# A change to a kernel

A Trainium2 kernel in raw Bass. Each change is traced through the code before it is run; then its result is given, and at the end why.

## The inputs

The reference program's inputs, by name, type and shape:

~~~text
x: float32 [4, 1024, 256]
ctx_1024: float32 [4, 77, 256]
L0_attn_in_proj_w: float32 [768, 256]
L0_attn_in_proj_b: float32 [768]
L0_attn_out_proj_w: float32 [256, 256]
L0_attn_out_proj_b: float32 [256]
L0_xattn_ln_gamma: float32 [256]
L0_xattn_ln_beta: float32 [256]
L0_xattn_w_q: float32 [256, 1024]
L0_xattn_w_kv: float32 [256, 2048]
L0_xattn_w_out: float32 [1024, 256]
L0_xattn_b_out: float32 [256]
L0_xattn_gate: float32 [1]
L0_ffn_w_gate: float32 [768, 256]
L0_ffn_w_up: float32 [768, 256]
L0_ffn_w_down: float32 [256, 768]
L1_attn_decay: float32 [16]
L1_attn_Wq: float32 [256, 256]
L1_attn_Wv: float32 [256, 256]
L1_attn_Wg: float32 [256, 256]
L1_attn_Wo: float32 [256, 256]
L1_attn_ln_gamma: float32 [256]
L1_attn_ln_beta: float32 [256]
L1_ffn_w_gate: float32 [704, 256]
L1_ffn_w_up: float32 [704, 256]
L1_ffn_w_down: float32 [256, 704]
~~~

## The kernel

This version passes the check below. Parts that the changes do not touch are left out, as marked.

~~~python
from contextlib import ExitStack, contextmanager
import concourse.bass as bass
from concourse import mybir
F32 = mybir.dt.float32
BF16 = mybir.dt.bfloat16
I32 = mybir.dt.int32
ALU = mybir.AluOpType
ACT = mybir.ActivationFunctionType
AX = mybir.AxisListType
RMAX = bass.bass_isa.ReduceOp.max
P = 128
B, S, D = 4, 1024, 256
CH = D // P
T = B * S
NT = T // P
TB = S // P
# ... lines 17 to 21 left out
HD0 = D // H0
GH = 4
NG = H0 // GH
ROWS = 6 * HD0
ROWSM = ROWS + 3
KV = 77
# ... lines 28 to 34 left out
    def sem(name):
        held.append(nc.alloc_semaphore(prefix + name))
        return held[-1]
# ... lines 38 to 40 left out
class Steps:
    def __init__(self, engine, sem, per=0, turn=0):
        self.engine, self.sem, self.per, self.base, self.k = engine, sem, per, turn * per, 0
# ... lines 44 to 68 left out
NP, NS, GROUPS = len(PIECES), len(PV_STEPS), B * NG
RUN = 8
def pieces_at(G, k):
    g, at, spread = (G + 1, k + NS - RUN, NS) if k < RUN else (G + 2, k - RUN, NS)
    if g == 1:
        at, spread = k, RUN
# ... lines 75 to 77 left out
def job_at(G, k):
# ... lines 79 to 93 left out
    if g == 2 and b < B - 1:
        return {0: ("v", b + 1, 0), 1: ("v", b + 1, 1), 3: ("v", b + 1, 2), 4: ("v", b + 1, 3), 5: ("qk", b + 1, 2, 0),
                7: ("qk", b + 1, 2, 1), 9: ("qk", b + 1, 3, 0), 10: ("qk", b + 1, 3, 1)}.get(k)
    return None
FIRST_JOBS = ([("x", 0, c, half) for half in range(2) for c in range(CH)] + [("qk", 0, n, half) for n in range(2) for half in range(2)]
              + [("v", 0, i) for i in range(4)] + [("qk", 0, n, half) for n in (2, 3) for half in range(2)] + [("maxima", 0)])
LAST_JOBS = ([("at", B - 1, c, 0) for c in range(CH)] + [("outputs", GROUPS - 1, 1)] + [("at", B - 1, c, 1) for c in range(CH)]
             + [("y", B - 1, i) for i in range(4)])
JOBS = FIRST_JOBS + [j for G in range(GROUPS) for j in [job_at(G, k) for k in range(NS)] if j] + LAST_JOBS
JOB_NO = {job: n for n, job in enumerate(JOBS)}
# ... lines 104 to 108 left out
def kept_by_act(n):
    return sum(job[0] in ("x", "v", "at") for job in JOBS[:n])
def kept_by_dve(n):
    return n - kept_by_act(n)
def stage_constants(nc, env, A):
# ... lines 114 to 134 stand in the diff
                step.then(pool.memset(env.ident[:], 0.0))
                step.then(pool.affine_select(out=env.ident[:], in_=env.ident[:], compare_op=ALU.not_equal, fill=1.0,
                                             base=0, pattern=[[-1, P]], channel_multiplier=1))
                step.then(pool.memset(env.mask_qk[:], 0.0))
                step.then(pool.affine_select(out=env.mask_qk[:], in_=env.mask_qk[:], compare_op=ALU.is_ge, fill=NEG,
                                             base=0, pattern=[[-1, P]], channel_multiplier=1))
                step.then(pool.memset(env.mhalf[:], -0.5))
                step.then(pool.memset(env.eps[:], EPS))
# ... lines 143 to 164 stand in the diff
        sb = lambda n, s, d=F32: ctx.enter_context(nc.sbuf_tensor(n, s, d))
        Qs = sb("Qs", [P, NG, GH, S], BF16)
        Ks = sb("Ks", [P, NG, GH, S], BF16)
        V = sb("V", [P, 2, TB, H0, 32])
        PT = sb("PT", [P, 3, GH, 512])
        part = [sb(f"part{k}", [P, 2, S], BF16) for k in range(3)]
        rest = sb("rest", [P, 2, 512])
        xT = sb("xT", [P, CH, S])
        aT = xT
        at = sb("at", [P, TB, D])
        OT = sb("OT", [P, 512])
        nm = sb("nm", [P, 2, GH, TB])
        nmp = sb("nmp", [P, 3, GH * TB], BF16)
        nmT = sb("nmT", [3 * GH * TB, P], BF16)
        rec = sb("rec", [P, 4, GH])
# ... lines 180 to 183 left out
        shift = sb("shift", [P, TB])
        banks = env.banks
        psO = banks[:, 6, :]
# ... lines 187 to 198 stand in the diff
        nm_split = sem("a_nm_split")
        nm_loaded = sem("a_nm_loaded")
        t_done = sem("a_t_done")
# ... lines 202 to 209 left out
        dstep = sem("a_dstep")
        pstep = sem("a_pstep")
        masked = sem("a_masked")
# ... lines 213 to 218 stand in the diff
            return banks[:, (NP * G + i) % 3, :]
        with nc.Block() as block:
            @block.sync
# ... lines 222 to 242 stand in the diff
                load_stack(0, 1)
                store_parts(0, 2)
                store_parts(0, 3)
# ... lines 246 to 261 left out
            def _(pool):
                step = Steps(pool, pstep)
                def take_bias(b):
# ... lines 265 to 270 stand in the diff
                    pool.wait_ge(dve_kept, kept_by_dve(JOB_NO[("qk", b, n, half)] + 1))
                    cols = slice(512 * half, 512 * half + 512)
                    step.then(pool.tensor_copy(part[1][:, n % 2, cols], rest[:, half, :]))
                    pool.tensor_tensor(part[2][:, n % 2, cols], rest[:, half, :], part[1][:, n % 2, cols], ALU.subtract).then_inc(rest_split, 1)
# ... lines 275 to 285 left out
                pool.memset(V[:, 0, :, :, HD0 + 1:32], 0.0).then_inc(ones_set, 1)
                pool.memset(V[:, 0, :, :, HD0:HD0 + 1], 1.0).then_inc(ones_set, 1)
                for n in (2, 3):
# ... lines 289 to 298 stand in the diff
                    pool.wait_ge(exp_done, GH * K + GH)
                    pool.affine_select(out=PT[:, K % 3, :, 0:P], in_=PT[:, K % 3, :, 0:P], compare_op=ALU.is_ge, fill=0.0, base=0,
                                       pattern=[[0, GH], [1, P]], channel_multiplier=-1).then_inc(masked, 1)
                for G in range(GROUPS):
                    b, g = G // NG, G % NG
                    for k in range(NS):
# ... lines 305 to 307 left out
                        if job and job[0] == "qk":
# ... lines 309 to 315 left out
            def _(act):
                def keep_x(b, c, half):
                    act.wait_ge(job_done, JOB_NO[("x", b, c, half)] + 1)
                    act.activation(xT[:, c, half * 512:half * 512 + 512], banks[:, job_bank(("x", b, c, half)), :], ACT.Copy).then_inc(act_kept, 1)
# ... lines 320 to 329 stand in the diff
                    act.wait_ge(job_done, JOB_NO[("v", b, i)] + 1)
                    act.activation(V[:, b % 2, 2 * i:2 * i + 2, :, 0:HD0], banks[:, job_bank(("v", b, i)), :].rearrange(
                        "p (t h d) -> p t h d", t=2, d=HD0), ACT.Copy).then_inc(act_kept, 1)
                def keep_at(b, c, half):
                    act.wait_ge(job_done, JOB_NO[("at", b, c, half)] + 1)
                    act.activation(aT[:, c, half * 512:half * 512 + 512], banks[:, job_bank(("at", b, c, half)), :],
                                   ACT.Identity, bias=env.b_in[:, 4 + c:5 + c]).then_inc(act_kept, 1)
                def keep(job):
                    if job and job[0] == "x":
                        keep_x(*job[1:])
                    if job and job[0] == "qk":
# ... lines 341 to 343 left out
                    if job and job[0] == "at":
                        keep_at(*job[1:])
                def exponent(G, k, h):
# ... lines 347 to 349 left out
                    act.wait_ge(t_done, GH * K + h + 1)
                    if h == 0 and K >= 3:
                        act.wait_ge(pv_done, K - 2)
                    act.activation(PT[:, K % 3, h, 0:n], scores_at(G, k, h)[:, 0:n], ACT.Exp, scale=HD0 ** -0.5).then_inc(exp_done, 1)
                def normal(b, t):
                    if t == 0:
                        act.wait_ge(rstd_done, b + 1)
                    act.activation(env.X[:, TB * b + t, :], env.X[:, TB * b + t, :], ACT.Identity, scale=rstd[:, t:t + 1],
                                   bias=shift[:, t:t + 1]).then_inc(x_done, 1)
                def place_maxima(G):
                    act.wait_ge(dve_kept, kept_by_dve(JOB_NO[("maxima", G)] + 1))
                    for s in range(3):
                        act.dma_start(Qs[ROWS + s:ROWS + s + 1, G % NG, :, :].rearrange("o h (t q) -> o (h t) q", q=P),
                                      nmT[GH * TB * s:GH * TB * (s + 1), :]).then_inc(nm_loaded, 16)
# ... lines 364 to 381 left out
            def _(dve):
                step = Steps(dve, dstep)
                def split_middle(b, n, half):
# ... lines 385 to 389 left out
                    dve.scalar_tensor_tensor(rest[:, half, :], banks[:, job_bank(("qk", b, n, half)), :], env.b_in[:, m:m + 1],
                                             part[0][:, n % 2, 512 * half:512 * half + 512], ALU.add, ALU.subtract).then_inc(dve_kept, 1)
# ... lines 392 to 411 left out
                def keep_maxima(G):
# ... lines 413 to 415 left out
                    dve.tensor_copy(nmT[:], banks[:, job_bank(("maxima", G)), :].bitcast(BF16)[0:3 * GH * TB, 0:P]).then_inc(dve_kept, 1)
# ... lines 417 to 428 left out
                def add_output(b, i):
# ... lines 430 to 433 left out
                    dve.tensor_tensor(X, banks[:, job_bank(("y", b, i)), :].rearrange("p (t n) -> p t n", t=2), X, ALU.add).then_inc(dve_kept, 1)
# ... lines 435 to 448 left out
                def keep(job):
                    if job and job[0] == "qk":
                        split_middle(*job[1:])
                    if job and job[0] == "maxima":
                        keep_maxima(*job[1:])
                    if job and job[0] == "outputs":
# ... lines 455 to 460 stand in the diff
                    maxima(0, i)
                split_maxima(0)
                keep_maxima(0)
                for G in range(GROUPS):
                    b, g = G // NG, G % NG
# ... lines 466 to 485 left out
            def _(pe):
# ... lines 487 to 529 left out
                def begin(job):
                    if job[0] == "x":
                        turn_x(*job[1:])
                    if job[0] == "qk":
# ... lines 534 to 540 left out
                    if job[0] == "at":
                        turn_at(*job[1:])
                    if job[0] == "y":
                        project_out(*job[1:])
                def all_kept_before(n):
                    pe.wait_ge(act_kept, kept_by_act(n))
                    pe.wait_ge(dve_kept, kept_by_dve(n))
# ... lines 548 to 554 stand in the diff
                    diag = k1 == P * (t + 1)
                    for a, h in enumerate(heads):
                        mm = pe.matmul(o[:, a * stride:a * stride + k1 - k0], Qs[0:ROWS, G % NG, h, t * P:(t + 1) * P],
                                       Ks[0:ROWS, G % NG, h, k0:k1], start=True, stop=True)
# ... lines 559 to 562 left out
                def scores(G, k, h):
                    c, j = PV_STEPS[k]
                    q0, q1 = max(512 * c, P * j), 512 * (c + 1)
                    n = GH * (NS * G + k) + h
# ... lines 567 to 573 left out
                def weigh(G, k):
# ... lines 575 to 579 left out
                    else:
                        pe.wait_ge(exp_done, GH * K + GH)
                    if j == 0 and 2 * G + c > 0:
                        pe.wait_ge(o_kept, 2 * G + c)
                    for h in range(GH):
                        mm = pe.matmul(psO[32 * h:32 * h + 32, q0 - 512 * c:512], V[:, (G // NG) % 2, j, GH * (G % NG) + h, :],
                                       PT[:, K % 3, h, 0:q1 - q0], start=j == 0, stop=j == 4 * c + 3, skip_group_check=True)
                    mm.then_inc(pv_done, 1)
                for n, job in enumerate(FIRST_JOBS[:-1]):
                    if job == ("qk", 0, 0, 0):
                        pe.wait_ge(act_kept, kept_by_act(n))
                    elif n >= 4:
                        pe.wait_ge(act_kept, kept_by_act(n - 3))
                        if kept_by_dve(n - 3) > 0:
                            pe.wait_ge(dve_kept, kept_by_dve(n - 3))
                    begin(job)
                for i in range(NP):
                    piece(0, i)
# ... lines 598 to 605 stand in the diff
                            scores(G, k, h)
                            if h < 2:
                                for p in pieces[h:h + 1]:
                                    piece(*p)
# ... lines 610 to 627 left out
                for i in range(4):
                    if i == 0:
                        pe.wait_ge(exp_done, GH * NS * GROUPS)
# ... lines 631 to 635 left out
def stage_cross_weights(nc, env, A):
    with ExitStack() as ctx:
        sem = ctx.enter_context(semaphores(nc))
        sb = lambda n, s, d=F32: ctx.enter_context(nc.sbuf_tensor(n, s, d))
# ... lines 640 to 652 left out
        loaded, done, tanhed, bo_done, bo_out, vw_in = (sem(n) for n in (
            "w_loaded", "w_done", "w_tanhed", "w_bo_done", "w_bo_out", "w_vw_in"))
        vw_out = [sem(f"w_vw_out{k}") for k in range(4)]
        kept = [sem("w_kept_dve"), sem("w_kept_act")]
        ps = env.banks
# ... lines 658 to 661 left out
        with nc.Block() as block:
            @block.sync
            def _(sp):
                sp.dma_start(cr[:], A["ctx_1024"].rearrange("b k c -> k b c")).then_inc(loaded, 16)
                sp.dma_start(wq, A["L0_xattn_w_q"].rearrange("(c p) n -> p c n", p=P)).then_inc(loaded, 16)
                sp.dma_start(wkv, A["L0_xattn_w_kv"].rearrange("(c p) n -> p c n", p=P)).then_inc(loaded, 16)
                sp.dma_start(wo, A["L0_xattn_w_out"].rearrange("(m p) n -> p m n", p=P)).then_inc(loaded, 16)
                sp.dma_start(gate[:], A["L0_xattn_gate"].partition_broadcast(P)).then_inc(loaded, 16)
                sp.dma_start(bo[:], A["L0_xattn_b_out"].rearrange("(o n) -> o n", o=1)).then_inc(loaded, 16)
                with nc.allow_non_contiguous_dma(reason="a column per partition"):
                    for k, name in enumerate(("L0_xattn_ln_gamma", "L0_xattn_ln_beta")):
                        sp.dma_start(env.x_gb[:, k, :], A[name].rearrange("(c p) -> p c", p=P)).then_inc(loaded, 16)
                sp.wait_ge(loaded, 128)
# ... lines 675 to 677 left out
                for n, (kind, at) in enumerate(JOBS):
                    if kind == "vw":
                        h, b = at
                        k = n - first["vw"]
                        sp.wait_ge(kept[n % 2], n // 2 + 1)
# ... lines 683 to 690 left out
            def keep(engine, copy, parity):
                for n, (kind, at) in enumerate(JOBS):
# ... lines 693 to 712 left out
                    ins.then_inc(kept[parity], 1)
            @block.scalar
            def _(act):
                act.wait_ge(loaded, 128)
                act.activation(tanh_gate[:], gate[:], ACT.Tanh).then_inc(tanhed, 1)
                act.wait_ge(tanhed, 1)
                act.activation(bo[:], bo[:], ACT.Identity, scale=tanh_gate[0:1, :]).then_inc(bo_done, 1)
                keep(act, lambda o, i, s: act.activation(o, i, ACT.Identity, scale=s), 1)
            @block.vector
            def _(dve):
                keep(dve, lambda o, i, s: dve.tensor_scalar(o, i, s, None, ALU.mult), 0)
            @block.tensor
            def _(pe):
                pe.wait_ge(loaded, 128)
                for n, (kind, at) in enumerate(JOBS):
                    if n >= 4:
                        pe.wait_ge(kept[n % 2], n // 2 - 1)
                    if n in first.values():
                        pe.wait_ge(kept[0], (n + 1) // 2)
                        pe.wait_ge(kept[1], n // 2)
# ... lines 733 to 768 left out
def stage_cross_attention(nc, env, A):
    with ExitStack() as ctx:
        sem = ctx.enter_context(semaphores(nc))
        sb = lambda n, s, d=F32: ctx.enter_context(nc.sbuf_tensor(n, s, d))
# ... lines 773 to 797 left out
        with nc.Block() as block:
            @block.vector
            def _(dve):
# ... lines 801 to 820 left out
                def normalise(n, u, k):
# ... lines 822 to 826 left out
                    dve.tensor_tensor(a, a, rec[:, u, h0:h1].unsqueeze(2).broadcast_to((P, h1 - h0, KV)), ALU.mult).then_inc(normed, 1)
# ... lines 828 to 918 left out
            def _(act):
                def exps(n, u):
                    for k, (h0, h1) in enumerate(BANK_HEADS):
# ... lines 922 to 927 left out
                        for h in range(h0, h1):
                            ins = act.activation(Pr[:, u, h * KV:(h + 1) * KV], psS[:, u, k, (h - h0) * KV:(h - h0 + 1) * KV], ACT.Exp,
                                                 bias=nmx[:, u, h:h + 1], accum_out=tot[:, u, h:h + 1])
# ... lines 931 to 1027 left out
class Tail:
    def __init__(self, nc, ctx, sem, env, name, slots, psX, scale=None, turned=True, shifts=False):
        sb = lambda n, s, d=F32: ctx.enter_context(nc.sbuf_tensor(name + n, s, d))
        self.env, self.psX, self.scale, self.slots, self.is_turned = env, psX, scale, slots, turned
        self.place = lambda n: n
# ... lines 1033 to 1078 left out
    def finish_scaled(self, act, n, u, x, r):
        act.wait_ge(self.shifted, 2 * n + 2)
        act.activation(x, r, ACT.Identity, scale=self.rstd[:, u:u + 1], bias=self.shift[:, u:u + 1]).then_inc(self.fin, 1)
# ... lines 1082 to 1102 left out
        sem = ctx.enter_context(semaphores(nc, name))
        sb = lambda n, s, d=F32: ctx.enter_context(nc.sbuf_tensor(name + n, s, d))
# ... lines 1105 to 1108 left out
            def _(dve):
                step = Steps(dve, chain)
                dve.tensor_reduce(most[:], amax, AX.X, ALU.max).then_inc(reduced, 1)
                dve.wait_ge(spread, 1)
                if unit is not None:
                    step.then(dve.tensor_tensor(allmost[:], allmost[:], unit, ALU.mult))
                step.then(dve.tensor_scalar(scale, allmost[:], 1.0 / QMAX, 1e-12, ALU.mult, ALU.max))
                step.then(dve.reciprocal(inv[:], scale))
                if unit is not None:
                    step.then(dve.tensor_tensor(factor, inv[:], unit, ALU.mult))
                else:
                    step.then(dve.tensor_copy(factor, inv[:]))
            @block.gpsimd
            def _(pool):
                pool.wait_ge(reduced, 1)
                pool.partition_all_reduce(allmost[:], most[:], P, RMAX).then_inc(spread, 1)
def stage_ffn0_weights(nc, env, A):
    with ExitStack() as ctx:
        sem = ctx.enter_context(semaphores(nc, "f_"))
        sb = lambda n, s, d=F32: ctx.enter_context(nc.sbuf_tensor(n, s, d))
        loaded = [sem(f"loaded{k}") for k in range(3)]
        quantised, turned, kept = sem("quantised"), sem("turned"), sem("kept")
# ... lines 1131 to 1139 left out
            def _(sp):
                sp.dma_start(Wg, A["L0_ffn_w_gate"].rearrange("(m p) c -> p m c", p=P)).then_inc(loaded[0], 16)
                sp.dma_start(Wu, A["L0_ffn_w_up"].rearrange("(m p) c -> p m c", p=P)).then_inc(loaded[1], 16)
                sp.dma_start(Wd, A["L0_ffn_w_down"].rearrange("(m p) c -> p m c", p=P)).then_inc(loaded[2], 16)
# ... lines 1144 to 1159 left out
            def _(act):
                for n, (_, _, _, dst) in enumerate(turns):
                    if n % 4 == 0:
                        act.wait_ge(turned, n // 4 + 1)
                    ins = act.activation(dst, env.banks[:, n // 4 % 8, (n % 4) * P:(n % 4 + 1) * P], ACT.Copy)
                    if n % 4 == 3:
                        ins.then_inc(kept, 1)
                act.wait_ge(kept, len(turns) // 4)
            @block.tensor
            def _(pe):
                for n, (src, m, c, _) in enumerate(turns):
                    if n % (len(turns) // 3) == 0:
                        pe.wait_ge(quantised, 6 * (n // (len(turns) // 3) + 1))
                    if n % 4 == 0 and n >= 32:
                        pe.wait_ge(kept, n // 4 - 7)
                    mm = pe.transpose(env.banks[:, n // 4 % 8, (n % 4) * P:(n % 4 + 1) * P], src[:, m, c * P:(c + 1) * P], env.ident[:])
                    if n % 4 == 3:
                        mm.then_inc(turned, 1)
def stage_ffn0(nc, env, A):
    with ExitStack() as ctx:
        sem = ctx.enter_context(semaphores(nc, "f0_"))
        sb = lambda n, s, d=F32: ctx.enter_context(nc.sbuf_tensor(n, s, d))
        env.wguT, env.wdT = sb("wguT", [P, CH, 2, F0]), sb("wdT", [P, M0, D])
# ... lines 1183 to 1190 left out
        ps = env.banks
# ... lines 1192 to 1203 left out
            def _(dve):
                dve.memset(magic[:], MAGIC)
                step = Steps(dve, x_int)
                for b in range(NBLK):
                    x = env.XT[:, :, BLK * b:BLK * (b + 1)]
                    step.then(dve.tensor_scalar(x, x, f_x, MAGIC, ALU.mult, ALU.add))
                    step.then(dve.tensor_scalar(x, x, MAGIC, None, ALU.subtract))
                with dve.Fori(0, NBLK) as b:
                    dve.wait_ge(g_kept, M0 * b + 2 * M0)
                    dve.tensor_reduce(most_h[:, bass.ds(b, 1), 0], H[:, :, bass.ds(BLK * b, BLK)], AX.XY, ALU.max,
                                      apply_absolute_value=True).then_inc(g_maxed, 1)
            @block.scalar
            def _(act):
                act.sem_inc(g_kept, M0)
                with act.Fori(0, NBLK) as b:
                    for m in range(M0):
                        act.wait_ge(g_done, M0 * b + m + 1)
                        act.activation(H[:, m, bass.ds(BLK * b, BLK)], ps[:, m, :], ACT.Copy).then_inc(g_kept, 1)
            @block.tensor
            def _(pe):
                with pe.Fori(0, NBLK) as b:
                    pe.wait_ge(x_int, 2 * b + 2)
                    project(pe, b, 0, g_done, (g_kept,))
# ... lines 1227 to 1282 left out
            def _(pool):
                def step(j, u):
                    pool.wait_ge(sig_int, j + 1)
                    pool.tensor_tensor(unit_of(j), unit_of(j), SG[:, u, :, :], ALU.mult).then_inc(prod, 1)
                units(pool, step)
            @block.tensor
            def _(pe):
                with pe.Fori(0, NBLK) as b:
                    project(pe, b, 1, u_done, (u_maxed,))
# ... lines 1292 to 1299 left out
            def _(dve):
                with dve.Fori(0, NBLK) as b:
                    Hb = H[:, :, bass.ds(BLK * b, BLK)]
                    dve.tensor_scalar(Hb, Hb, f_2, MAGIC, ALU.mult, ALU.add).then_inc(h_step, 1)
                    dve.wait_ge(h_step, b + 1)
                    dve.tensor_scalar(Hb, Hb, MAGIC, None, ALU.subtract).then_inc(h_int, 1)
                    dve.wait_ge(h_int, b + 1)
                    dve.wait_ge(v_int, M0 * b + 2 * M0)
                    dve.scalar_tensor_tensor(out=Hb, in0=U[:], scalar=-MAGIC, in1=Hb, op0=ALU.add, op1=ALU.mult).then_inc(hu, 1)
                    dve.wait_ge(hu, b + 1)
                    dve.tensor_reduce(most_h[:, bass.ds(b, 1), 0], Hb, AX.XY, ALU.max, apply_absolute_value=True).then_inc(hu_maxed, 1)
            @block.scalar
            def _(act):
                act.sem_inc(v_int, M0)
                with act.Fori(0, NBLK) as b:
                    for m in range(M0):
                        act.wait_ge(v_done, M0 * b + m + 1)
                        if m == 0:
                            act.wait_ge(hu, b)
                        act.activation(U[:, m, :], ps[:, m, :], ACT.Identity, scale=f_u, bias=magic[:]).then_inc(v_int, 1)
            @block.tensor
            def _(pe):
                with pe.Fori(0, NBLK) as b:
                    project(pe, b, 1, v_done, (v_int,))
# ... lines 1324 to 1350 left out
                def _(pool):
                    def step(n, u):
                        tail.root(pool, n, u)
                        tail.store(pool, n, u)
                    tiles(pool, step)
                    pool.wait_ge(tail.stored, NT)
                @block.scalar
                def _(act):
                    tiles(act, lambda n, u: tail.keep(act, n, u))
                    act.wait_ge(tail.xkept, NT)
# ... lines 1361 to 1377 left out
        def _(dve):
            if b is None:
                dve.tensor_scalar(out, a, factor, None, ALU.mult).then_inc(multiplied, 1)
            else:
                dve.tensor_tensor(out, a, b, ALU.mult).then_inc(multiplied, 1)
            dve.wait_ge(multiplied, 1)
# ... lines 1384 to 1391 left out
LASTF = F1 - (M1 - 1) * P
# ... lines 1393 to 1398 left out
def stage_retention(nc, env, A):
    with ExitStack() as ctx:
        sem = ctx.enter_context(semaphores(nc, "r_"))
        sb = lambda n, s, d=F32: ctx.enter_context(nc.sbuf_tensor("r_" + n, s, d))
# ... lines 1403 to 1414 left out
        ps = env.banks
        tail = Tail(nc, ctx, sem, env, "r", 4, ps[:, 7, :])
        loaded, turned, kept = sem("loaded"), sem("wturned"), sem("wkept")
# ... lines 1418 to 1423 left out
            def _(sp):
                for k, name in enumerate(("Wv", "Wq", "Wg", "Wo")):
                    sp.dma_start(W[:, :, k, :], A["L1_attn_" + name].rearrange("(m p) c -> p m c", p=P)).then_inc(loaded, 16)
                with nc.allow_non_contiguous_dma(reason="a column per partition"):
                    for k, name in enumerate(("L1_attn_ln_gamma", "L1_attn_ln_beta")):
                        sp.dma_start(gb[:, k, :], A[name].rearrange("(c p) -> p c", p=P)).then_inc(loaded, 16)
                    heads = A["L1_attn_decay"]
                    for h in range(16):
                        sp.dma_start(lam[16 * (h % 8):16 * (h % 8) + 16, h // 8:h // 8 + 1],
                                     heads[h:h + 1].partition_broadcast(16)).then_inc(loaded, 16)
                weights.load(sp, A)
            @block.tensor
            def _(pe):
                pe.wait_ge(loaded, 16 * 22)
                for k in range(4):
                    for c in range(CH):
                        for m in range(CH):
                            mm = pe.transpose(ps[:, k, (CH * c + m) * P:(CH * c + m + 1) * P], W[:, m, k, c * P:(c + 1) * P], env.ident[:])
                    mm.then_inc(turned, 1)
            @block.vector
            def _(dve):
                for k in range(4):
                    dve.wait_ge(turned, k + 1)
                    dve.tensor_copy(WT[:, :, k, :], ps[:, k, :].rearrange("p (c n) -> p c n", c=CH)).then_inc(kept, 1)
                dve.wait_ge(kept, 4)
# ... lines 1449 to 1453 left out
            def _(sp):
                sp.wait_ge(env.costs_set, 1)
                for b in range(B):
                    sp.dma_start(env.D_d[b:b + 1, 0:CHUNKS * (SLOTS + 1) * W5].rearrange("o (c x) -> (o c) x", c=CHUNKS),
                                 env.costs[GROUP * b:GROUP * b + CHUNKS, :]).then_inc(env.costs_blank, 16)
# ... lines 1459 to 1594 left out
def stage_distances(nc, env, A):
    with ExitStack() as ctx:
        sem = ctx.enter_context(semaphores(nc, "e_"))
        sb = lambda n, s, d=F32: ctx.enter_context(nc.sbuf_tensor("e_" + n, s, d))
# ... lines 1599 to 1609 left out
        part = sb("part", [KV, B, D])
        (loaded, turned, kept, squared, set_, sq_done, d_done, clamped, rooted, sent, parts, rough, refining, logged) = (sem(n) for n in (
            "loaded", "turned", "kept", "squared", "set", "sq_done", "d_done", "clamped", "rooted", "sent", "parts", "rough", "refining", "logged"))
        ps = env.banks
        with nc.Block() as block:
            @block.sync
            def _(sp):
                sp.dma_start(context[:], A["ctx_1024"].rearrange("b k c -> k b c")).then_inc(loaded, 16)
                sp.wait_ge(env.costs_blank, 16 * B)
                full = (CHUNKS - 1) * W5
                for b in range(B):
                    sp.wait_ge(rooted, 2 * b + 2)
                    skewed = env.D_d[b:b + 1, :].rearrange("o (c s w) -> (o s) c w", s=SLOTS + 2, w=W5)[1:1 + KV]
                    sp.dma_start(skewed[:, 0:CHUNKS - 1, :], Dr[:, b, 0:full].rearrange("k (c w) -> k c w", w=W5)).then_inc(sent, 16)
                    sp.dma_start(skewed[:, CHUNKS - 1:CHUNKS, 0:S - full], Dr[:, b:b + 1, full:S]).then_inc(sent, 16)
                    sp.wait_ge(sent, 32 * (b + 1))
                    sp.dma_start(env.costs[GROUP * b:GROUP * b + CHUNKS, :],
                                 env.D_d[b:b + 1, 0:CHUNKS * (SLOTS + 1) * W5].rearrange("o (c x) -> (o c) x", c=CHUNKS)).then_inc(env.costs_in, 16)
            @block.gpsimd
            def _(pool):
                for n in range(NBLK):
                    if n >= 2:
                        pool.wait_ge(d_done, n - 1)
                    x = env.XT[:, :, n * BLK:(n + 1) * BLK]
                    pool.tensor_tensor(sq[:, n % 2, :, :], x, x, ALU.mult).then_inc(sq_done, 1)
# ... lines 1635 to 1702 left out
class Ffn1Weights:
    def __init__(self, nc, ctx, sem, env):
        sb = lambda n, s, d=F32: ctx.enter_context(nc.sbuf_tensor("g_" + n, s, d))
        self.env = env
        self.loaded, self.zeroed, self.quantised, self.turned, self.kept = (
            sem("w_" + n) for n in ("loaded", "zeroed", "quantised", "turned", "kept"))
# ... lines 1709 to 1714 left out
        rows = lambda m: P if m < M1 - 1 else LASTF
# ... lines 1716 to 1719 left out
    def load(self, queue, A):
        full = (M1 - 1) * P
        for w, name in ((self.gate, "L1_ffn_w_gate"), (self.up, "L1_ffn_w_up")):
            queue.dma_start(w[:, 0:M1 - 1, :], A[name][0:full].rearrange("(m p) c -> p m c", p=P)).then_inc(self.loaded, 16)
            queue.dma_start(w[0:LASTF, M1 - 1, :], A[name][full:F1]).then_inc(self.loaded, 16)
        queue.dma_start(self.down, A["L1_ffn_w_down"].rearrange("(m p) c -> p m c", p=P)).then_inc(self.loaded, 16)
# ... lines 1726 to 1729 left out
    def quantise(self, dve, k):
        part, at = k // 8, k % 8
# ... lines 1732 to 1736 left out
        if k == 0:
            dve.wait_ge(self.loaded, 80)
# ... lines 1739 to 1742 left out
        if at == 1:
            dve.wait_ge(self.quantised, 10 * part + 1)
            dve.tensor_scalar(scale, inv, 1.0 / FP4_MAX, 1e-12, ALU.mult, ALU.max).then_inc(self.quantised, 1)
            dve.wait_ge(self.quantised, 10 * part + 2)
            dve.tensor_scalar(inv, inv, LESS / FP4_MAX, 1e-12 * LESS, ALU.mult, ALU.max).then_inc(self.quantised, 1)
            dve.wait_ge(self.quantised, 10 * part + 3)
            dve.reciprocal(inv, inv).then_inc(self.quantised, 1)
        if at == 2:
            dve.wait_ge(self.quantised, 10 * part + 4)
            dve.tensor_tensor(blocks, blocks, spread(inv), ALU.mult).then_inc(self.quantised, 1)
        if at == 3:
            dve.wait_ge(self.quantised, 10 * part + 5)
            fp4_exponent(dve, W, self.magic[:]).then_inc(self.quantised, 1)
        if at == 4:
            dve.wait_ge(self.quantised, 10 * part + 6)
            fp4_magic(dve, self.magic[:]).then_inc(self.quantised, 1)
        if at == 5:
            dve.wait_ge(self.quantised, 10 * part + 7)
            dve.tensor_tensor(W, W, self.magic[:], ALU.add).then_inc(self.quantised, 1)
        if at == 6:
            dve.wait_ge(self.quantised, 10 * part + 8)
            dve.tensor_tensor(W, W, self.magic[:], ALU.subtract).then_inc(self.quantised, 1)
        if at == 7:
            dve.wait_ge(self.quantised, 10 * part + 9)
            dve.tensor_tensor(blocks, blocks, spread(scale), ALU.mult).then_inc(self.quantised, 1)
    def turn(self, pe):
        pe.wait_ge(self.quantised, 20)
        for k, (src, r, q, dst) in enumerate(self.turns):
            if k >= 8:
                pe.wait_ge(self.kept, k - 7)
            pe.transpose(self.env.banks[0:q, k % 8, 0:r], src, self.env.ident[0:r, 0:r]).then_inc(self.turned, 1)
    def keep(self, act):
        for k, (src, r, q, dst) in enumerate(self.turns):
            act.wait_ge(self.turned, k + 1)
            act.activation(dst, self.env.banks[0:q, k % 8, 0:r], ACT.Copy).then_inc(self.kept, 1)
        act.wait_ge(self.kept, len(self.turns))
def stage_warping(nc, env, A):
    with ExitStack() as ctx:
        sem = ctx.enter_context(semaphores(nc, "d_"))
        sb = lambda n, s, d=F32: ctx.enter_context(nc.sbuf_tensor("d_" + n, s, d))
# ... lines 1783 to 1797 left out
        (bound, carried, scanned, kept, chosen, started, ready, marked, left, mark_kept, sent) = (sem(n) for n in (
# ... lines 1799 to 1805 left out
        with nc.Block() as block:
# ... lines 1807 to 1820 left out
            def _(act):
                act.wait_ge(bound, 1)
                for s in range(SLOTS):
                    u, v = s % 2, 1 - s % 2
                    act.wait_ge(scanned, s + 1)
                    act.activation(Df[:, bass.ds(s * W5, W5)], least[:, u, :], ACT.Copy).then_inc(kept, 1)
                    act.activation(R[:, bass.ds(s + 1, 1), :], row[:, u:u + 1, :], ACT.Copy).then_inc(kept, 1)
                weights.keep(act)
            @block.tensor
            def _(pe):
                weights.turn(pe)
            @block.vector
            def _(dve):
                dve.wait_ge(bound, 3)
                dve.wait_ge(env.costs_in, 16 * B)
                dve.sem_inc(kept, 4)
                for s in range(SLOTS):
                    u, v = s % 2, 1 - s % 2
                    costs = Df[:, bass.ds(s * W5 + W5, W5)]
                    dve.wait_ge(kept, 2 * s + 2)
# ... lines 1841 to 1847 left out
                dve.wait_ge(kept, 2 * SLOTS + 4)
# ... lines 1849 to 1862 left out
        with nc.Block() as block:
# ... lines 1864 to 1883 left out
            def _(act):
                for n in range(SLOTS):
                    u, v = n % 2, 1 - n % 2
                    act.wait_ge(marked, n + 1)
                    act.activation(H[:, bass.ds((SLOTS - 1 - n) * W5, W5)], mark[:, u, 1:W1][:, ::-1], ACT.Copy).then_inc(mark_kept, 1)
            @block.sync
            def _(sp):
                marks = env.path_d.rearrange("b (g x) -> (b g) x", g=GROUP)
                def load_path(c0, c1, left):
                    for b in reversed(range(B)):
# ... lines 1894 to 1896 left out
                        if c1 > c2:
                            sp.dma_start(env.path[:, b:b + 1, c2 * W5:S], skewed[:, c2:c1, 0:S - c2 * W5]).then_inc(left, 16)
                sp.wait_ge(mark_kept, SLOTS - PHASE + 1)
                sp.dma_start(marks[:, PHASE * W5:SLOTS * W5], H[:, PHASE * W5:SLOTS * W5]).then_inc(sent, 16)
                sp.wait_ge(sent, 16)
                load_path(PHASE, CHUNKS, env.path_first)
                sp.wait_ge(mark_kept, SLOTS + 1)
                sp.dma_start(marks[:, 0:PHASE * W5], H[:, 0:PHASE * W5]).then_inc(sent, 16)
                sp.wait_ge(sent, 32)
                load_path(0, PHASE, env.path_rest)
def stage_ffn1(nc, env, A, out):
    with ExitStack() as ctx:
        sem = ctx.enter_context(semaphores(nc, "h_"))
        sb = lambda n, s, d=F32: ctx.enter_context(nc.sbuf_tensor("h_" + n, s, d))
        NX, NH = D // QB, F1 // QB
# ... lines 1912 to 1920 left out
        ps = env.banks
# ... lines 1922 to 1936 left out
        def place(n):
            return TB * (B - 1 - n % B) + TB - 1 - n // B
        first.place = final.place = place
# ... lines 1940 to 1946 left out
        with nc.Block() as block:
# ... lines 1948 to 2068 left out
            def _(dve):
# ... lines 2070 to 2084 left out
                def scales(n):
                    has_x, has_h = exists(n + 2), exists(n)
                    part = slice(0 if has_x else NX, NX + NH if has_h else NX)
# ... lines 2088 to 2093 left out
                    dve.tensor_scalar(inv[:, n % 2, part], most[:, part], LESS / FP4_MAX, 1e-12 * LESS, ALU.mult, ALU.max).then_inc(halved, 1)
                    if later(n, 3):
                        dve.wait_ge(h_quantised, n - 2)
                    dve.tensor_scalar(scale[:, n % 3, part], most[:, part], 1.0 / FP4_MAX, 1e-12, ALU.mult, ALU.max).then_inc(halved, 1)
                    dve.wait_ge(halved, 2 * (n + 3))
                    dve.reciprocal(inv[:, n % 2, part], inv[:, n % 2, part]).then_inc(scaled, 1)
# ... lines 2100 to 2185 left out
            def _(sp):
                for n in range(NT):
                    u = n % 2
                    sp.wait_ge(final.fin, n + 1)
                    sp.dma_start(out_tiles[:, place(n):place(n) + 1, :], final.xo[:, u:u + 1, :]).then_inc(out_sent[u], 16)
                for u in range(2):
                    sp.wait_ge(out_sent[u], 16 * (NT // 2))
def decoder(nc, A, out):
    env = Env()
    with ExitStack() as ctx:
        sb = lambda n, s, d=F32: ctx.enter_context(nc.sbuf_tensor(n, s, d))
        env.banks = ctx.enter_context(nc.psum_tensor("banks", [P, 8, 512], F32))
        env.X = sb("X", [P, NT, D])
        env.ident = sb("ident", [P, P])
        env.identb = sb("identb", [P, P], BF16)
        env.mhalf, env.eps, env.zero = sb("mhalf", [P, 8]), sb("eps", [P, 8]), sb("zero", [P, 1])
        env.amax = sb("amax", [P, NT])
        with ExitStack() as c1:
            sb1 = lambda n, s, d=F32: c1.enter_context(nc.sbuf_tensor(n, s, d))
            env.parts_d = nc.dram_tensor("parts_d", [B, NG, 2, 3, HD0, GH, S], BF16, kind="Internal").ap()
# ... lines 2206 to 2211 stand in the diff
            env.w_inT = sb1("w_inT", [P, CH, 3 * D])
            env.w_outT = sb1("w_outT", [P, CH, D])
            stage_constants(nc, env, A)
            stage_self_attention(nc, env, A)
        env.ctx3 = sb("ctx3", [KV, B, 3, D], BF16)
        env.D_d = nc.dram_tensor("D_d", [B, CHUNKS * (SLOTS + 2) * W5], F32, kind="Internal").ap()
        env.path_d = nc.dram_tensor("path_d", [B, GROUP * SLOTS * W5], BF16, kind="Internal").ap()
        env.XT = sb("XT", [P, CH, T])
# ... lines 2220 to 2227 left out
        sem = ctx.enter_context(semaphores(nc, "w1_"))
        env.costs_set, env.costs_blank, env.costs_in, env.path_first, env.path_rest = (sem(n) for n in (
            "costs_set", "costs_blank", "costs_in", "path_first", "path_rest"))
        env.path = sb("path", [KV, B, S], BF16)
        env.wguT = sb("wguT1", [P, CH, 2, F1])
        env.wdT = sb("wdT1", [P, M1, D])
# ... lines 2234 to 2250 left out
    arrays, A = {}, {}
# ... lines 2252 to 2254 left out
        A[name] = nc.dram_tensor(f"in_{name}_dram", a.shape, _mybir.dt.from_np(a.dtype), kind="ExternalInput").ap()
# ... lines 2256 to 2259 left out
~~~

## The check

Each version is built for the chip and then run in the instruction-level simulator with its race detector on. The run must end, and the outputs must be finite and agree with the reference within bounds. A version can fail by a data race, a semaphore race, a deadlock, NaN or inf, wrong values, a read of memory that it has not written, or a refusal by the build. The simulator fills memory that was never written with NaN and refuses most reads of bytes that still belong to an earlier tile. The race detector takes semaphore waits and drains, with what follows from them, as order. Queue order serves between TensorE's matmuls and transposes, except in the row-tile case below; on another engine it does not order a compute instruction's write after an earlier compute instruction's read, whatever the distance. It also counts as data races, when nothing orders them, two engines on one PSUM bank and 32-partition quadrant, reads included; two matmuls from different row tiles of one tiling mode into one bank and quadrant; and two Pool instructions in which different Q7 cores both read or both write the same 16 partitions, the cores being counted from each operand's start partition. A wait on an engine's compute instruction covers its earlier compute instructions. Most reads of SBUF or PSUM bytes last written under another tensor's name are refused, padding included.

## Change 1, to the kernel above

~~~diff
--- before.py
+++ after.py
@@ -114,21 +114,24 @@
     with ExitStack() as ctx:
         sem = ctx.enter_context(semaphores(nc))
         sb = lambda n, s, d=F32: ctx.enter_context(nc.sbuf_tensor(n, s, d))
-        loaded, made, turned, kept, step = (sem(n) for n in ("c_loaded", "c_made", "c_turned", "c_kept", "c_step"))
+        in_loaded, out_loaded, bias_loaded, made, turned, kept, ordered = (sem(n) for n in (
+            "c_in_loaded", "c_out_loaded", "c_bias_loaded", "c_made", "c_turned", "c_kept", "c_ordered"))
+        bias = sb("bias", [6, P])
+        bias_dh = sb("bias_dh", [6, P])
         w_in = sb("w_in", [P, 6, D])
         w_out = sb("w_out", [P, 2, D])
         with nc.Block() as block:
             @block.sync
             def _(sp):
+                sp.dma_start(w_in[:], A["L0_attn_in_proj_w"].rearrange("(m p) c -> p m c", p=P)).then_inc(in_loaded, 16)
+                sp.dma_start(w_out[:], A["L0_attn_out_proj_w"].rearrange("(m p) c -> p m c", p=P)).then_inc(out_loaded, 16)
                 sp.dma_start(env.X[:, 0:TB, :], A["x"][0].rearrange("(t p) c -> p t c", p=P)).then_inc(env.x_loaded[0], 16)
-                sp.dma_start(w_in[:], A["L0_attn_in_proj_w"].rearrange("(m p) c -> p m c", p=P)).then_inc(loaded, 16)
-                sp.dma_start(w_out[:], A["L0_attn_out_proj_w"].rearrange("(m p) c -> p m c", p=P)).then_inc(loaded, 16)
-                with nc.allow_non_contiguous_dma(reason="a bias' column per partition"):
-                    sp.dma_start(env.b_in[:], A["L0_attn_in_proj_b"].rearrange("(m p) -> p m", p=P)).then_inc(loaded, 16)
-                sp.dma_start(env.b_out[:], A["L0_attn_out_proj_b"].partition_broadcast(P)).then_inc(loaded, 16)
+                sp.dma_start(env.b_out[:], A["L0_attn_out_proj_b"].partition_broadcast(P)).then_inc(env.b_out_loaded, 16)
                 for b in range(1, B):
                     sp.dma_start(env.X[:, TB * b:TB * b + TB, :], A["x"][b].rearrange("(t p) c -> p t c", p=P)).then_inc(env.x_loaded[b], 16)
-                sp.wait_ge(loaded, 64)
+            @block.scalar
+            def _(act):
+                act.dma_start(bias[:], A["L0_attn_in_proj_b"].rearrange("(m p) -> m p", p=P)).then_inc(bias_loaded, 16)
             @block.gpsimd
             def _(pool):
                 step = Steps(pool, made)
@@ -143,22 +146,41 @@
                 step.then(pool.memset(env.zero[:], 0.0))
             @block.tensor
             def _(pe):
-                pe.wait_ge(loaded, 64)
                 pe.wait_ge(made, 7)
+                pe.wait_ge(in_loaded, 16)
                 for c in range(CH):
-                    for m in range(8):
-                        w = w_in[:, m, c * P:(c + 1) * P] if m < 6 else w_out[:, m - 6, c * P:(c + 1) * P]
-                        mm = pe.transpose(env.ps[:, c * 1024 + m * P:c * 1024 + (m + 1) * P], w, env.ident[:])
+                    for m in range(6):
+                        mm = pe.transpose(env.ps[:, c * 1024 + m * P:c * 1024 + (m + 1) * P], w_in[:, m, c * P:(c + 1) * P], env.ident[:])
+                    mm.then_inc(turned, 1)
+                pe.wait_ge(ordered, 1)
+                for k, rows in enumerate((bias_dh, bias)):
+                    mm = pe.transpose(env.banks[:, 4, 8 * k:8 * k + 6], rows[:], env.ident[0:6, 0:6])
+                mm.then_inc(turned, 1)
+                pe.wait_ge(out_loaded, 16)
+                for c in range(CH):
+                    for m in range(2):
+                        mm = pe.transpose(env.banks[:, 5 + c, m * P:(m + 1) * P], w_out[:, m, c * P:(c + 1) * P], env.ident[:])
                     mm.then_inc(turned, 1)
             @block.vector
             def _(dve):
                 dve.wait_ge(made, 7)
                 dve.tensor_copy(env.identb[:], env.ident[:]).then_inc(kept, 1)
+                dve.wait_ge(bias_loaded, 16)
+                dve.tensor_copy(bias_dh[:].rearrange("m (f d h) -> m f d h", f=2, d=HD0),
+                                bias[:].rearrange("m (f h d) -> m f d h", f=2, h=GH)).then_inc(ordered, 1)
                 for c in range(CH):
                     dve.wait_ge(turned, c + 1)
-                    dve.tensor_copy(env.w_inT[:, c, :], env.ps[:, c * 1024:c * 1024 + 768]).then_inc(kept, 1)
-                    dve.tensor_copy(env.w_outT[:, c, :], env.ps[:, c * 1024 + 768:c * 1024 + 1024]).then_inc(kept, 1)
-                dve.wait_ge(kept, 5)
+                    qk = env.ps[:, c * 1024:c * 1024 + 2 * D]
+                    dve.tensor_copy(env.w_inT[:, c, 0:2 * D].rearrange("p (f d h) -> p f d h", f=8, d=HD0),
+                                    qk.rearrange("p (f h d) -> p f d h", f=8, h=GH)).then_inc(kept, 1)
+                    dve.tensor_copy(env.w_inT[:, c, 2 * D:3 * D], env.ps[:, c * 1024 + 2 * D:c * 1024 + 3 * D]).then_inc(kept, 1)
+                dve.wait_ge(turned, CH + 1)
+                dve.tensor_copy(env.b_in[:, 0:4], env.banks[:, 4, 0:4]).then_inc(kept, 1)
+                dve.tensor_copy(env.b_in[:, 4:6], env.banks[:, 4, 12:14]).then_inc(kept, 1)
+                for c in range(CH):
+                    dve.wait_ge(turned, CH + 1 + c + 1)
+                    dve.tensor_copy(env.w_outT[:, c, :], env.banks[:, 5 + c, 0:D]).then_inc(kept, 1)
+                dve.wait_ge(kept, 1 + 2 * CH + 2 + CH)
 def stage_self_attention(nc, env, A):
     with ExitStack() as ctx:
         sem = ctx.enter_context(semaphores(nc))
@@ -187,12 +209,13 @@
         parts_d = env.parts_d
         x_loaded = env.x_loaded
         ones_set = sem("a_ones_set")
+        more_ones = sem("a_more_ones")
         job_done = sem("a_job_done")
         act_kept = sem("a_act_kept")
         dve_kept = sem("a_dve_kept")
         high_split = sem("a_high_split")
         rest_split = sem("a_rest_split")
-        parts_out = [sem(f"a_parts_out{n}") for n in range(4)]
+        parts_out = [[sem(f"a_parts_out{n}_{half}") for half in range(2)] for n in range(4)]
         stacked = [sem(f"a_stacked{g}") for g in range(NG)]
         s_done = sem("a_s_done")
         s_maxed = sem("a_s_maxed")
@@ -213,6 +236,7 @@
         ORDER = (0, 2, 1, 3)
         HM_RUNS = ((0, 0, 0, 1, 3), (0, 3, 1, 1, 2), (1, 3, 0, 2, 1), (1, 5, 0, 1, 1))
         L_RUNS = ((0, 5, 2, 1, 1), (1, 0, 0, 3, 1))
+        LOADS = sum(times for *_, times in HM_RUNS + L_RUNS)
         def scores_at(G, k, h):
             return banks[:, 3 + (GH * (NS * G + k) + h) % 3, :]
         def piece_at(G, i):
@@ -222,21 +246,20 @@
             def _(sp):
                 def store_parts(b, n):
                     sp.wait_ge(rest_split, 8 * b + 2 * n + 2)
-                    for kind in range(3):
-                        for half in range(2):
+                    for half in range(2):
+                        for kind in range(3):
                             g = 2 * (n // 2) + half
-                            sp.dma_start(parts_d[b:b + 1, g, n % 2, kind].rearrange("o d h n -> (o h) d n"),
-                                         part[kind][64 * half:64 * half + 64, n % 2, :]).then_inc(parts_out[n], 16)
+                            sp.dma_start(parts_d[b:b + 1, g, n % 2, kind].rearrange("o d h n -> (o d h) n"),
+                                         part[kind][64 * half:64 * half + 64, n % 2, :]).then_inc(parts_out[n][half], 16)
                 def load_stack(b, g):
                     for n in (2 * (g // 2), 2 * (g // 2) + 1):
-                        sp.wait_ge(parts_out[n], 96 * (b + 1))
+                        sp.wait_ge(parts_out[n][g % 2], 48 * (b + 1))
                     if b > 0:
                         sp.wait_ge(t_done, GH * NS * (NG * (b - 1) + g + 1))
                     for qk_no, place, kind, n, times in HM_RUNS + L_RUNS:
-                        src = parts_d[b:b + 1, g, qk_no, kind:kind + n].rearrange("o k d h n -> o (k d) (h n)")
-                        if times > 1:
-                            src = src.broadcast_to((times, n * HD0, GH * S))
-                        sp.dma_start((Qs, Ks)[qk_no][HD0 * place:HD0 * (place + n * times), g, :, :], src).then_inc(stacked[g], 16)
+                        src = parts_d[b:b + 1, g, qk_no, kind:kind + n].rearrange("o k d h n -> (o k d) (h n)")
+                        for at in range(place, place + n * times, n):
+                            sp.dma_start((Qs, Ks)[qk_no][HD0 * at:HD0 * (at + n), g, :, :].rearrange("r h n -> r (h n)"), src).then_inc(stacked[g], 16)
                 store_parts(0, 0)
                 store_parts(0, 1)
                 load_stack(0, 0)
@@ -265,6 +288,7 @@
                     pool.wait_ge(job_done, JOB_NO[("x", b, 1, 1)] + 1)
                     if b == 0:
                         pool.wait_ge(x_loaded[b], 16)
+                        pool.wait_ge(env.b_out_loaded, 16)
                     pool.tensor_tensor(env.X[:, TB * b:TB * b + TB, :], env.X[:, TB * b:TB * b + TB, :],
                                        env.b_out[:].unsqueeze(1).broadcast_to((P, TB, D)), ALU.add).then_inc(res_kept, 1)
                 def split_rest(b, n, half):
@@ -289,10 +313,10 @@
                     for half in range(2):
                         split_rest(0, n, half)
                 pool.wait_ge(rest_split, 8)
-                pool.memset(Ks[ROWS:P, :, :, :], 1.0).then_inc(ones_set, 1)
-                pool.wait_ge(ones_set, 3)
-                pool.memset(V[:, 1, :, :, HD0 + 1:32], 0.0).then_inc(ones_set, 1)
-                pool.memset(V[:, 1, :, :, HD0:HD0 + 1], 1.0).then_inc(ones_set, 1)
+                pool.memset(Ks[ROWS:P, 1:NG, :, :], 1.0).then_inc(more_ones, 1)
+                pool.wait_ge(more_ones, 1)
+                pool.memset(V[:, 1, :, :, HD0 + 1:32], 0.0).then_inc(more_ones, 1)
+                pool.memset(V[:, 1, :, :, HD0:HD0 + 1], 1.0).then_inc(more_ones, 1)
                 take_bias(0)
                 def mask(G, k):
                     K = NS * G + k
@@ -320,10 +344,12 @@
                 def split_high(b, n, half):
                     m = ORDER[n]
                     act.wait_ge(job_done, JOB_NO[("qk", b, n, half)] + 1)
-                    if half == 0 and n >= 2:
-                        act.wait_ge(parts_out[n - 2], 96 * (b + 1))
-                    if half == 0 and n < 2 and b > 0:
-                        act.wait_ge(parts_out[n + 2], 96 * b)
+                    if half == 0:
+                        for sent in range(2):
+                            if n >= 2:
+                                act.wait_ge(parts_out[n - 2][sent], 48 * (b + 1))
+                            elif b > 0:
+                                act.wait_ge(parts_out[n + 2][sent], 48 * b)
                     act.activation(part[0][:, n % 2, 512 * half:512 * half + 512], banks[:, job_bank(("qk", b, n, half)), :],
                                    ACT.Identity, bias=env.b_in[:, m:m + 1]).then_inc(high_split, 1)
                 def keep_v(b, i):
@@ -455,6 +481,7 @@
                         normalise(*job[1:])
                     if job and job[0] == "y":
                         add_output(*job[1:])
+                dve.memset(Ks[ROWS:P, 0, :, :], 1.0).then_inc(ones_set, 1)
                 for job in FIRST_JOBS[:-1]:
                     keep(job)
                 for i in range(NP):
@@ -548,7 +575,7 @@
                 def piece(G, i):
                     t, heads, k0, k1, stride = PIECES[i]
                     if i == 0:
-                        pe.wait_ge(stacked[G % NG], 96 * (G // NG + 1))
+                        pe.wait_ge(stacked[G % NG], 16 * LOADS * (G // NG + 1))
                     if NP * G + i >= 3:
                         pe.wait_ge(s_maxed, NP * G + i - 2)
                     o = piece_at(G, i)
@@ -598,8 +625,10 @@
                 all_kept_before(len(FIRST_JOBS) - 1)
                 turn_maxima(0)
                 all_kept_before(len(FIRST_JOBS))
-                pe.wait_ge(ones_set, 5)
+                pe.wait_ge(ones_set, 3)
                 for G in range(GROUPS):
+                    if G == 1:
+                        pe.wait_ge(more_ones, 3)
                     for k in range(NS):
                         pieces = pieces_at(G, k)
                         for h in range(GH):
@@ -2206,6 +2235,7 @@
             env.ps = env.banks[:, 0:4, :].rearrange("p a n -> p (a n)")
             sem1 = c1.enter_context(semaphores(nc, "in_"))
             env.x_loaded = [sem1(f"x_loaded{b}") for b in range(B)]
+            env.b_out_loaded = sem1("b_out_loaded")
             env.mask_qk = sb1("mask_qk", [P, P], BF16)
             env.b_in = sb1("b_in", [P, 6])
             env.b_out = sb1("b_out", [P, D])
~~~

### Trace

1. The diff, hunk by hunk.
 - Constants, loads: `loaded` splits into `in_loaded`, `out_loaded`, `bias_loaded`, with `ordered` and `env.b_out_loaded` added. New SBUF `bias`, `bias_dh` [6, 128]. The bias goes on the ACT queue and SP's final wait goes.
 - Constants, PE and DVE: input weights to banks 0-3, bias to bank 4, output weights to banks 5 and 6. The q/k columns are permuted (h d) to (d h). `kept` ends at 9.
 - Semaphores: `more_ones` is new and `parts_out` becomes 4 x 2.
 - `LOADS`, `store_parts`, `load_stack`: per-half semaphores, flattened patterns, repeats as separate DMAs.
 - `take_bias`: a wait on `b_out_loaded`.
 - Pool memsets: `Ks[ROWS:P, 1:NG]` and V turn 1 count on `more_ones`. DVE sets `Ks[ROWS:P, 0]`.
 - `split_high`: waits on both halves. `piece`: waits on 16 * LOADS.
 - PE: `ones_set` 3, then `more_ones` 3 at G = 1. `env.b_out_loaded` is allocated in `sem1`.

2. Sizes. The store takes 64 partitions per group, and `"o d h n"` with GH = 4 fills them, so HD0 = 16, H0 = 16, NG = 4, ROWS = 96, ROWSM = 99. A 128-row block is f=2, h=4, d=16, and 2*D = 512 is f=8. Both rearranges factor exactly. Each is a partition plus three free dimensions with equal shapes [.., f, 16, 4] on the two sides.

3. Does any read in the constants stage precede its data? PE waits `made` 7 (the seven Pool steps: ident twice, mask twice, mhalf, eps, zero) and `in_loaded` 16, then reads `w_in`. It waits `ordered` 1 before the bias transposes. DVE increments that after `dve.wait_ge(bias_loaded, 16)`, so both `bias_dh` and the DMA-written `bias` are ordered for PE. `w_out` is read after `out_loaded` 16. Each load semaphore carries one DMA, so 16 means landed, as the Trainium skill's DMA page requires.

4. Do the banks collide? c=0 writes 0..767 (banks 0, 1) and c=1 writes 1024..1791 (banks 2, 3). DVE reads c=0 after `turned` 1 while PE can only be in banks 2 to 6. It reads c=1 after 2, bank 4 after 3 (`CH + 1`), and banks 5 and 6 after 4 and 5. PE never returns to a bank. The two bias transposes both read partitions 0-5, so they share one row tile, and nothing else writes bank 4. The PSUM page of the Trainium skill asks for a guard by bank and quadrant, and these waits give it by bank.

5. Is the six-row transpose legal and fully written? Input [6, 128], identity [6, 6], output [128, 6], fp32: the same form as `banks[0:q, k % 8, 0:r], src, ident[0:r, 0:r]`. k=0 fills columns 0-5 and k=1 columns 8-13. DVE reads 0:4 (permuted q/k rows) and 12:14, which are rows 4 and 5 of plain `bias`, the v bias. `keep_at` uses `4 + c`, so the order there must be plain, and it is.

6. Does the stage end safely? `kept` increments: 1 + 2*2 + 2 + 2 = 9, equal to `1 + 2 * CH + 2 + CH`. DVE's last waits cover every PE transpose, so `w_in`, `w_out`, `bias` and `bias_dh` have no access in flight. The X and `b_out` DMAs are still in flight, but their targets and semaphores belong to `env` and `c1`. The X loads were outside `loaded` before too. A cycle? DVE needs `bias_loaded` before `ordered`, and PE's first `turned` increments need only loads and `made`. None closes.

7. `b_out`: SP no longer waits for it. Its printed reader is `take_bias`. For b=0 Pool waits `env.b_out_loaded` 16, and later batches come behind that wait on the same engine. Closed. An unseen reader cannot be judged.

8. Does the permutation agree end to end? `w_inT` q/k columns are (f d h), hence projected rows 64*half..+64 are (d h). The biases are permuted within m in the same way and read as `b_in[:, m:m + 1]`. The store writes `"o d h n -> (o d h) n"`, giving row (d, h) to `parts_d[.., d, h, :]`. The old store mapped partition (h d) to the same DRAM place, so the DRAM content is unchanged. The h stride is S and the d stride GH*S, so they merge. V columns 512:768 are copied plainly.

9. Loads. (0,0,0,1,3): at = 0, 1, 2. (0,3,1,1,2): at = 3, 4. (1,3,0,2,1): `range(3, 5, 2)` gives 3. (1,5,0,1,1): 5. (0,5,2,1,1): 5. (1,0,0,3,1): `range(0, 3, 3)` gives 0. That is nine DMAs, and `LOADS` = 3+2+1+1+1+1 = 9. Q parts by slot are 0,0,0,1,1,2 and K parts 0,1,2,0,1,0, as before. In the source k has stride HD0*GH*S, so (k d) merges. Shapes are [16n, 4096] on both sides, and the destination partitions move through dim 0 only. PE waits 144 for batch 0 and 576 for batch 3, all increments of those batches. The next batch's loads wait for `t_done` of that group, so they cannot fill an earlier count.

10. Does a half semaphore lose an order? Group g = 2*(n//2)+half is stored under `parts_out[n][half]`, three DMAs, 48 per batch. `load_stack` for g=1 waits `[0][1]` and `[1][1]` at 48, and for g=2 `[2][0]` and `[3][0]`: exactly the DMAs writing that DRAM. The reuse of `part` is the other side. `split_high(b, 2, 0)` waits both halves of `parts_out[0]` at 48(b+1), and `split_high(1, 0, 0)` waits both halves of `parts_out[2]` at 48. Each is the full store of that slot. Can a later store fill one of these counts? The next store to the same n follows ACT's own wait through high, middle and rest splits, so no.

11. Is the divided ones memset ordered? `ones_set` gets two from Pool (V turn 0) and one from DVE. PE waits for 3, which is all of them, so mixed sources are no ambiguity. DVE writes partitions 96-127 of Ks group 0, while the loads write 0-95. Pieces read `0:ROWS` only, so looking ahead to group 1 during G=0 touches no ones. Rows 96-98 of Ks group 1 are first needed by scores of G=1, after `more_ones` 3. V turn 1 serves b=1, G=4, also after it.

12. Pool cores: the Ks memset starts at partition 96, so core 0 serves 96-111, which core 6 serves in operands starting at 0. `pool.wait_ge(rest_split, 8)` covers what came before and `pool.wait_ge(more_ones, 1)` stands before the V memsets. Both crossings are ordered. Could PE at G=1 wait for ever? The Pool instructions reaching `more_ones` 3 need only the `rest_split` work of the first jobs, which stands before G=0 in Pool's queue.

13. The added space is 1 KiB per partition in a stage with small buffers. The DVE memset is SBUF only, starting at partition 96. No use of the changed semaphores can be read in the omitted lines, so nothing is rested on them.

14. Forecast: no fault follows from the printed lines. The riskiest new access is the scores' read of Ks rows 96-98, now filled by two engines. It is closed by `pe.wait_ge(ones_set, 3)` for group 0 and `pe.wait_ge(more_ones, 3)` for the rest. Next is the (d h) order, closed by the matching store pattern. A pass is expected.

Verdict before the run: it passes the check (chance of passing: 88 in 100).

### Result

The version passed the check. It also gave the right result on a Trainium2 chip.

## Why change 1 passed

A near version failed with a data race:

~~~text
RaceCondition: Serialization hazard (Pool instruction with Q7 core 0 writing SBUF partitions 96-111 then Pool instruction with Q7 core 6 writing SBUF partitions 96-111): the earlier instruction is Pool instruction #32 and engine Pool is only synchronized with Pool instructions through #31 when the current instruction issues; two Q7 cores both reading, or both writing, the same 16 SBUF partitions at the same time can corrupt data and hang the Pool engine (seen on trn2 hardware). Make the Pool engine wait for the earlier instruction's completion before it issues the current one.
Earlier instruction:
[cut]
~~~

From that version to this one:

~~~diff
--- before.py
+++ after.py
@@ -315,4 +315,5 @@
                 pool.wait_ge(rest_split, 8)
                 pool.memset(Ks[ROWS:P, 1:NG, :, :], 1.0).then_inc(more_ones, 1)
+                pool.wait_ge(more_ones, 1)
                 pool.memset(V[:, 1, :, :, HD0 + 1:32], 0.0).then_inc(more_ones, 1)
                 pool.memset(V[:, 1, :, :, HD0:HD0 + 1], 1.0).then_inc(more_ones, 1)
~~~

The easiest place to break was the Pool queue around `pool.memset(Ks[ROWS:P, 1:NG, :, :], 1.0)`. ROWS is 96, so this operand starts at partition 96 and Q7 core 0 writes partitions 96-111. The next Pool instruction, `pool.memset(V[:, 1, :, :, HD0 + 1:32], 0.0)`, starts at partition 0, so core 6 writes 96-111. The bytes differ, but two cores would be writing the same 16 partitions at once.

The passing version puts `pool.wait_ge(more_ones, 1)` between them, and that count is reached only by the Ks memset. The near version lacks exactly this line. Its message names core 0 writing 96-111, then core 6 writing 96-111, with Pool synchronised only through the instruction before the earlier one. That fits the Ks memset followed by the first V memset.

On the other side of the Ks memset, `pool.wait_ge(rest_split, 8)` covers the full-partition split work. The deciding rule, cores counted from the operand's start and a wait needed between them, comes from the check's text and the message. The Trainium skill's GPSIMD page adds that consecutive Pool instructions are no barrier between cores.

The group 0 memset now runs on DVE, and `pe.wait_ge(ones_set, 3)` still collects all three early increments.

The trace in hindsight. The forecast was right. Step 12 decided it: it named core 0 against core 6 on partitions 96-111 and both waits that order the crossings. The counts hold on recount: nine load DMAs, so 144 for batch 0 and 576 for batch 3; 48 per half and batch; `kept` 9; `more_ones` 3.



Step 14 ranked the scores' read of Ks rows as riskiest, while the near run points at the Pool crossing. Steps 7 and 13 left readers in omitted lines open; the pass settles these for the check, and the correct chip result agrees.

To carry over. When a change moves or splits a Pool memset whose operand starts at a partition other than 0, check that a wait on its completion or an explicit drain stands before the next Pool instruction whose start partition makes another Q7 core write the same 16 partitions, even when the tensors differ.
